# Graph neural network: edge aggregation, adjacency build, and six propagation rounds

A Trainium2 kernel in raw Bass, and a series of changes to it. Each change is traced through the code, then its result is given.

Two passes over the edges build one-hot matrices on ACT and products on DVE, and PE scatters them into PSUM sums, while GpSimd adds edge entries into the interleaved matrix `both` by indirect DMA. Round 0 then streams `both` as 50 half-blocks through the four slots of `big`: PE multiplies each half by columns held in the eight slots of `zring`, ACT copies out the odd values and DVE the even ones. ACT stores those copies to `adj_w` and `adj_c` from staging buffers, except that nine blocks of the first matrix stay in `kept`. Rounds 1 and 2 reuse the first matrix and rounds 3 to 5 the second, with 16 blocks streamed and nine in `kept`. Semaphores counting loads, copies, stores, matmuls and column refills order the five queues.

## The inputs

The reference program's inputs, by name, type and shape:

~~~text
x: float32 [3125, 32]
src: int32 [100000]
dst: int32 [100000]
edge_attr_3: float32 [100000, 3]
edge_attr_32: float32 [100000, 32]
edge_weight: float32 [100000]
L0_gnn_u: float32 [1, 8]
L0_gnn_W1: float32 [128, 64]
L0_gnn_b1: float32 [128]
L0_gnn_gamma: float32 [128]
L0_gnn_beta: float32 [128]
L0_gnn_W2: float32 [32, 128]
L0_gnn_b2: float32 [32]
L1_gnn_w1: float32 [1, 64]
L1_gnn_b1: float32 [64]
L1_gnn_w2: float32 [64, 384]
L1_gnn_b2: float32 [384]
L3_gnn_gammas: float32 [3, 32]
L3_gnn_betas: float32 [3, 32]
~~~

## The kernel

This version passes the check below. Parts that the changes do not touch are left out, as marked.

~~~python
from contextlib import ExitStack
from math import sqrt
import concourse.bass as bass
from concourse import mybir
ALU = mybir.AluOpType
ACT = mybir.ActivationFunctionType
F32 = mybir.dt.float32
BF16 = mybir.dt.bfloat16
I32 = mybir.dt.int32
AX = mybir.AxisListType.X
P = 128
NODES, EDGES, FEAT = 3125, 100000, 32
NA = -(-NODES // P)
NP = NA * P
LAST = NODES - (NA - 1) * P
CH = -(-EDGES // (16 * P)) * 16
STEPS = CH // 4
PAIRS = CH // 2
PARTS = (2, 4)
HI = [-(-NA // n) for n in PARTS]
A_LO = 13
KEPT = 9
RING = NA - KEPT
HID0, HID1 = 128, 64
MSG = 34
ROW = 96
ZERO_PIECES = 20
HALF = NP // 2
FIRST = 150
BEHIND = 3
ORDER0 = [*range(RING // 2), *range(RING // 2 + KEPT, NA), *range(RING // 2, RING // 2 + KEPT)]
NCOL = [(n, min(512, NP - n)) for n in range(0, NP, 512)]
EPS = 1e-5
ALPHA = 0.9
BIG = NP * NP
def ds(start, size):
    if isinstance(start, int):
        return slice(start, start + size)
    return bass.ds(start, size)
def gnn_program(nc, x_in, src_in, dst_in, srcT_in, dstT_in, ea3_in, ea32_in, ew_in, ewT_in,
                w1T_in, b1_in, gamma_in, beta_in, w2T_in, b2_in, l1w1_in, l1b1_in, l1w2_in, l1b2_in,
                gam3_in, bet3_in, out):
    with ExitStack() as ctx:
        def sb(name, shape, dt=F32):
            return ctx.enter_context(nc.sbuf_tensor(name, shape, dt))
        def sem(name):
            return ctx.enter_context(nc.semaphore(name))
        both = nc.dram_tensor("both", [BIG + 2 * P, 2], F32, kind="Internal").ap()
        adj_w = nc.dram_tensor("adj_w", [NP, NP], F32, kind="Internal").ap()
        adj_c = nc.dram_tensor("adj_c", [NP, NP], F32, kind="Internal").ap()
        keys_dram = nc.dram_tensor("keys_dram", [CH, P], F32, kind="Internal").ap()
        feat_dram = nc.dram_tensor("feat_dram", [NP, ROW], F32, kind="Internal").ap()
# ... lines 53 to 61 left out
        valid = sb("valid", [P, NA])
        kept = sb("kept", [P, KEPT, NP])
        kept_all = kept[:, :, :].rearrange("p k n -> p (k n)")
        placed = [0]
        def edge(*dims, dt=F32, parts=P):
            n = 1
            for d in dims:
                n *= d
            words = n // 2 if dt == BF16 else n
            lo = placed[0]
            placed[0] += words
            assert placed[0] <= KEPT * NP
            v = kept_all[0:parts, lo:lo + words]
            if dt != F32:
                v = v.bitcast(dt)
            if len(dims) == 1:
                return v
            names = ["d%d" % i for i in range(len(dims))]
            return v.rearrange("p (%s) -> p %s" % (" ".join(names), " ".join(names)), **dict(zip(names, dims)))
        src_i = edge(CH, dt=I32)
        dst_i = edge(CH, dt=I32)
# ... lines 83 to 129 left out
        fsum = sb("fsum", [P, 6, FEAT])
        bnst = sb("bnst", [P, len(NCOL), 6])
        bnagg = sb("bnagg", [P, 6])
        zring = sb("zring", [P, 8, FEAT])
        big = sb("big", [P, 4, NP])
        zeros = big[:, 0, :]
        table = big[:, 0, 0:NA * ROW].rearrange("p (a r) -> p a r", a=NA)
        cat = big[:, 1, 0:NA * 64].rearrange("p (a r) -> p a r", a=NA)
        catT = big[0:64, 2, :]
        actT = big[:, 3, :]
        rel = big[:, 1, 0:CH * 3].rearrange("p (c i) -> p c i", i=3)
        rlen = big[:, 3, 2 * CH:3 * CH]
        rinv = big[:, 3, 3 * CH:4 * CH]
        rings = big[:, 1:3, :].rearrange("p s n -> p (s n)")
        dist2 = rings[:, 0:4 * 512].rearrange("p (k n) -> p k n", k=4)
        onehot = rings[:, 4 * 512:12 * 512].rearrange("p (q k n) -> p q k n", q=2, k=4)
        rel2 = big[:, 2, 0:CH * 3].rearrange("p (c i) -> p c i", i=3)
        tmp_i = big[:, 3, 0:CH].bitcast(I32)
        wrest = big[:, 3, CH:2 * CH]
        prod_all = prod[:, :, :, :].rearrange("p q k n -> p (q k n)")
        stage_c = prod_all[:, 0:2 * HALF].rearrange("p (t n) -> p t n", t=2)
        stage_w = kept[:, KEPT - 1, :].rearrange("p (t n) -> p t n", t=2)
        srcT = prod_all[0:112, 0:7 * P].bitcast(I32)
        dstT = prod_all[0:112, 7 * P:14 * P].bitcast(I32)
        keyT = prod_all[0:112, 14 * P:21 * P]
        normT = big[:, 1, :]
        aggT = prod_all[:, 0:NP]
        ps = ctx.enter_context(nc.psum_tensor("ps", [P, 8, 512], F32))
        s_in = {n: sem("in_" + n) for n in ("idx", "idxT", "rel", "w", "x", "wts")}
        s_const = sem("const")
        s_zero = sem("zeros_set")
        s_zeroed = sem("adj_zeroed")
        s_keyT = sem("keyT_ready")
        s_keysd = sem("keys_in_dram")
        s_dve = sem("dve_chain")
        s_edge = sem("edge_data_ready")
        s_rlen2 = sem("rel_sq_ready")
        s_rlen = sem("rel_len_ready")
        s_krow = [sem(f"keyrow{q}") for q in range(2)]
        s_attr = [sem(f"attr{q}") for q in range(2)]
        s_wrow = [sem(f"wrow{q}") for q in range(2)]
        s_gath = [sem(f"gath{q}") for q in range(2)]
# ... lines 172 to 194 left out
        s_std = sem("std_ready")
        s_cat = sem("cat_ready")
        s_catT = sem("catT_in_psum")
        s_catTc = sem("catT_copied")
        s_h0 = sem("hidden0_in_psum")
        s_act0 = sem("act0_ready")
        s_norm = sem("norm0_ready")
        s_out0 = sem("out0_in_psum")
        s_w2 = sem("w2mix_ready")
        s_table = sem("table_ready")
        s_feat = sem("feat_in_dram")
        s_z = sem("z_ready")
        s_zr = sem("zring_ready")
        s_blk = [sem(f"adj_block{q}") for q in range(4)]
        s_kept = sem("kept_blocks")
        s_mm = sem("block_used")
        s_half = sem("first_half_used")
        s_ld = [sem(f"half{q}_loaded") for q in range(4)]
        s_wcp = sem("w_half_copied")
        s_ccp = sem("c_half_copied")
        s_wout = [sem(f"w_half{q}_stored") for q in range(2)]
        s_cout = [sem(f"c_half{q}_stored") for q in range(2)]
        s_aggc = sem("agg_copied")
        s_agga = sem("agg_copied_act")
        s_turn = sem("agg_turned")
        s_fs = sem("feature_sums")
        s_fsp = sem("feature_sums_in_psum")
        s_fin = sem("result_ready")
        s_out = sem("out_stored")
        def steps(eng, body):
            for s in range(2):
                body(s, s, 0)
            with eng.Fori(1, STEPS // 2 - 1) as t:
                for q in range(2):
                    body(t * 2 + q, q, t)
            for s in range(STEPS - 2, STEPS):
                body(s, s % 2, s // 2)
        def first(s, n=2):
            return isinstance(s, int) and s < n
        def is_last(s, n=1):
            return isinstance(s, int) and s >= STEPS - n
        def part_sums(n, part, width, rows=None):
            per_bank = PARTS[n] // 2
            c0 = part % per_bank * HI[n] * width
            return ps[:, part // per_bank, c0:c0 + (HI[n] if rows is None else rows) * width]
        block = ctx.enter_context(nc.Block())
        @block.sync
        def _(sp):
# ... lines 243 to 260 left out
            def load_keys(d, q):
                if not first(d):
                    sp.wait_ge(s_gap, 2 * (d - 1))
                row = keys_dram[ds(2 * d, 2), :].rearrange("(o c) p -> o (c p)", o=1)
                sp.dma_start(keyrow[:, q, :], row.broadcast_to([P, 2 * P])).then_inc(s_krow[q], 16)
            def load0(s, q, t):
                load_keys(s, q)
                if not first(s):
                    sp.wait_ge(s_prod[0], 4 * (s - 1))
                sp.dma_start(attr[:, q, :, :].rearrange("p k f -> p (k f)"),
                             ea32_in[:, ds(s * (4 * FEAT), 4 * FEAT)]).then_inc(s_attr[q], 16)
# ... lines 272 to 274 left out
            def load1(s, q, t):
                load_keys(s + STEPS, q)
                if not first(s):
                    sp.wait_ge(s_hid, s - 1)
                row = ewT_in[ds(4 * s, 4), :].rearrange("(o c) p -> o (c p)", o=1)
                sp.dma_start(wrow[:, q, :], row.broadcast_to([HID1, 4 * P])).then_inc(s_wrow[q], 16)
            steps(sp, load1)
            sp.wait_ge(s_add, 32 * PAIRS)
            sp.wait_ge(s_feat, 16)
            sp.wait_ge(s_sum[1], CH)
            pairs_of = both[0:BIG, :].rearrange("(s d) o -> s (d o)", d=NP)
            for j in range(2 * NA):
                i, half = j // 2, j % 2
                m = ORDER0[i]
                if j >= 4:
                    sp.wait_ge(s_mm if half else s_half, i - 1)
                    sp.wait_ge(s_wcp, j - 3)
                    sp.wait_ge(s_ccp, j - 3)
                sp.dma_start(big[:, j % 4, :],
                             pairs_of[m * P:(m + 1) * P, half * NP:(half + 1) * NP]).then_inc(s_ld[j % 4], 16)
            sp.wait_ge(s_half, NA)
            sp.wait_ge(s_mm, NA)
            sp.wait_ge(s_wcp, 2 * NA)
            sp.wait_ge(s_ccp, 2 * NA)
            for t in range(2):
                sp.wait_ge(s_wout[t], 16 * RING)
            def load_round(r, adj):
                for i in range(RING):
                    if i >= 12:
                        sp.wait_ge(s_mm, r * NA + (i + KEPT - 3))
                    elif i >= 4 or not first(r):
                        sp.wait_ge(s_mm, r * NA + (i - 3))
                    m = i if i < RING // 2 else i + KEPT
                    sp.dma_start(big[:, i % 4, :], adj[m * P:(m + 1) * P, :]).then_inc(s_blk[i % 4], 16)
            load_round(1, adj_w)
            load_round(2, adj_w)
            for t in range(2):
                sp.wait_ge(s_cout[t], 16 * NA)
            sp.wait_ge(s_mm, 2 * NA + RING // 2 + KEPT)
            for c in range(KEPT):
                m = RING // 2 + c
                sp.dma_start(kept[:, c, :], adj_c[m * P:(m + 1) * P, :]).then_inc(s_kept, 16)
            with sp.Fori(3, 6) as r:
                load_round(r, adj_c)
            sp.wait_ge(s_fin, 1)
            sp.dma_start(out[0:(NA - 1) * P, :].rearrange("(a b) f -> b a f", b=P),
                         x[:, 0:NA - 1, :]).then_inc(s_out, 16)
            sp.dma_start(out[(NA - 1) * P:NODES, :], x[0:LAST, NA - 1, :]).then_inc(s_out, 16)
            sp.wait_ge(s_out, 32)
        @block.gpsimd
        def _(pool):
            pool.memset(zeros, 0.0).then_inc(s_zero, 1)
            pool.memset(ident[:, :], 0.0).then_inc(s_const, 1)
            pool.memset(earlier[:, :], 1.0).then_inc(s_const, 1)
            pool.memset(valid[:, :], 1.0).then_inc(s_const, 1)
            pool.wait_ge(s_const, 3)
            pool.affine_select(out=ident[:, :], in_=ident[:, :], compare_op=ALU.not_equal, fill=1.0,
                               base=0, pattern=[[-1, P]], channel_multiplier=1).then_inc(s_const, 1)
# ... lines 333 to 336 left out
            pool.iota(iota_b[:, :], [[1, PARTS[1] * P]], base=0, channel_multiplier=0,
                      allow_small_or_imprecise_dtypes=True).then_inc(s_const, 1)
            pool.iota(iota_a[:, :], [[1, HI[0]]], base=0, channel_multiplier=0,
                      allow_small_or_imprecise_dtypes=True).then_inc(s_const, 1)
            pool.iota(spare[:, :], [[P, 2]], base=BIG, channel_multiplier=1,
                      allow_small_or_imprecise_dtypes=True).then_inc(s_const, 1)
            last_entry = pool.to_reg(BIG + 2 * P - 1)
            last_node = pool.to_reg(NP - 1)
            def add_pair(d):
                pool.wait_ge(s_idx, d + 1)
                if d:
                    pool.wait_ge(s_add, 32 * d)
                for j in range(2):
                    pool.indirect_dma_start(both,
                                            bass.IndirectOffsetOnAxis(ap=sc_idx[:, 2 * d + j:2 * d + j + 1], axis=0),
                                            sc_val[:, d, j, :], None, bounds_check=last_entry,
                                            compute_op=ALU.add).then_inc(s_add, 16)
            def gather(s, ks):
                if s >= 2:
                    pool.wait_ge(s_terms, 2 * (s - 1))
                for k in ks:
                    pool.indirect_dma_start(gath[:, s % 2, k, :], None, feat_dram,
                                            bass.IndirectOffsetOnAxis(ap=src_i[:, 4 * s + k:4 * s + k + 1], axis=0),
                                            bounds_check=last_node).then_inc(s_gath[s % 2], 16)
# ... lines 361 to 376 left out
        def _(act):
            act.wait_ge(s_zero, 1)
            act.wait_ge(s_keysd, 16)
            act.dma_start(both[BIG:BIG + 2 * P, :].rearrange("(p c) o -> p (c o)", p=P),
                          zeros[:, 0:4]).then_inc(s_zeroed, 16)
            def zero_piece(t, half):
                lo = half * (BIG // 2)
                act.dma_start(both[ds(t * (BIG // ZERO_PIECES // 2) + lo, BIG // ZERO_PIECES // 2), :]
                              .rearrange("(p i c) o -> p i (c o)", p=P, i=2),
                              zeros[:, 0:BIG // ZERO_PIECES // P // 2].unsqueeze(1)
                              .broadcast_to([P, 2, BIG // ZERO_PIECES // P // 2])).then_inc(s_zeroed, 16)
            for t in range(2):
                for half in range(2):
                    zero_piece(t, half)
            ln = [0]
            def std():
                ln[0] += 1
                act.wait_ge(s_var, ln[0])
                act.activation(st[:, 3, :], st[:, 2, :], ACT.Sqrt).then_inc(s_std, 1)
# ... lines 396 to 399 left out
            def compare(d, q):
                act.wait_ge(s_krow[q], d * 8 - q * 8 + 16)
                if not first(d, 1):
                    act.wait_ge(s_same, d)
                for i in range(2):
                    act.activation(key_gap[:, i, :], keyrow[:, q, :], ACT.Square, scale=-1.0,
                                   bias=key[:, ds(2 * d + i, 1)]).then_inc(s_gap, 1)
                act.wait_ge(s_gap, 2 * d + 2)
                if not first(d):
                    act.wait_ge(s_ded, d - 1)
                act.activation(same[:, q, :, :], key_gap[:, :, :], ACT.Relu, scale=-1.0,
                               bias=1.0).then_inc(s_same, 1)
            def onehots(n, s, q, bcol):
                wide = PARTS[n] * P
                if not first(s, 1):
                    act.wait_ge(s_oh[n], s)
                for k in range(4):
                    act.activation(dist2[:, k, 0:wide], iota_b[:, 0:wide], ACT.Square, scale=-1.0,
                                   bias=bcol[:, ds(4 * s + k, 1)]).then_inc(s_dist[n], 1)
                act.wait_ge(s_dist[n], 4 * (s + 1))
                if not first(s):
                    act.wait_ge(s_sum[n], 4 * (s - 1))
                act.activation(onehot[:, q, :, 0:wide], dist2[:, :, 0:wide], ACT.Relu, scale=-1.0,
                               bias=1.0).then_inc(s_oh[n], 1)
            act.wait_ge(s_edge, 1)
            def phase0(s, q, t):
                compare(s, q)
                onehots(0, s, q, b_src)
# ... lines 428 to 433 left out
            with act.Fori(ZERO_PIECES - 1, STEPS // 2) as t:
                for q in range(2):
                    phase0(t * 2 + q, q, t)
            for n, (c0, w) in enumerate(NCOL):
                act.wait_ge(s_h0, n + 1)
                act.activation(actT[:, c0:c0 + w], ps[:, 6 + n % 2, 0:w], ACT.Relu,
                               bias=b1[:, 0:1]).then_inc(s_act0, 1)
            act.wait_ge(s_var, 2)
# ... lines 442 to 444 left out
            def phase1(s, q, t):
                compare(s + STEPS, q)
                act.wait_ge(s_wrow[q], 16 * (t + 1))
                if not first(s):
                    act.wait_ge(s_rad, 2 * (s - 1))
                act.activation(hidT[0:HID1, q, :], wrow[:, q, :], ACT.Relu, scale=l1w1[:, 0:1],
                               bias=l1b1[:, 0:1]).then_inc(s_hid, 1)
                if not first(s):
                    act.wait_ge(s_prod[1], 4 * (s - 1))
                act.activation(res[:, q, :, 40:41], wt[:, ds(4 * s, 4)].unsqueeze(2), ACT.Copy).then_inc(s_wcol, 1)
                onehots(1, s, q, b_dst)
            steps(act, phase1)
            std()
            ln[0] += 1
            act.wait_ge(s_var, ln[0])
            act.activation(dinv[:, :, :], dinv[:, :, :], ACT.Sqrt).then_inc(s_std, 1)
            def group_z(g):
                act.activation(zring[:, 4 * (g % 2):4 * (g % 2) + 4, :], zn[:, ORDER0[4 * g]:ORDER0[4 * g] + 4, :],
                               ACT.Copy).then_inc(s_zr, 1)
            act.wait_ge(s_z, 1)
            group_z(0)
            group_z(1)
            for j in range(2 * NA):
                i, half, t = j // 2, j % 2, j % 2
                m = ORDER0[i]
                act.wait_ge(s_ld[j % 4], 16 * (j // 4 + 1))
                if i < RING and j >= 2:
                    act.wait_ge(s_wout[t], 16 * (j // 2))
                w_to = stage_w[:, t, :] if i < RING else kept[:, i - RING, half * HALF:(half + 1) * HALF]
                if i == NA - 1:
                    act.wait_ge(s_wout[t], 16 * RING)
                act.activation(w_to, big[:, j % 4, :].rearrange("p (n o) -> p n o", o=2)[:, :, 1],
                               ACT.Copy).then_inc(s_wcp, 1)
                if i < RING:
                    act.wait_ge(s_wcp, j + 1)
                    act.dma_start(adj_w[m * P:(m + 1) * P, half * HALF:(half + 1) * HALF],
                                  stage_w[:, t, :]).then_inc(s_wout[t], 16)
                act.wait_ge(s_ccp, j + 1)
                act.dma_start(adj_c[m * P:(m + 1) * P, half * HALF:(half + 1) * HALF],
                              stage_c[:, t, :]).then_inc(s_cout[t], 16)
                if half and i % 4 == 3:
                    act.wait_ge(s_half, i + 1)
                    act.wait_ge(s_mm, i + 1)
                    if i < 19:
                        group_z(i // 4 + 2)
                    elif i == 19:
                        act.activation(zring[:, 0:1, :], zn[:, ORDER0[NA - 1]:ORDER0[NA - 1] + 1, :],
                                       ACT.Copy).then_inc(s_zr, 1)
            def copy_sums(r):
                act.wait_ge(s_mm, NA * (r + 1))
                if r == 0:
                    act.wait_ge(s_half, NA)
                for n in (1, 3, 5, 6):
                    c0, w = NCOL[n]
                    act.activation(aggT[:, c0:c0 + w], ps[:, n, 0:w], ACT.Copy).then_inc(s_agga, 1)
            for t in range(2):
                act.wait_ge(s_cout[t], 16 * NA)
            copy_sums(0)
            for r in range(1, 6):
                act.wait_ge(s_z, r + 1)
                def copy_z(i, half):
                    if not first(i, 1):
                        act.wait_ge(s_mm, NA * r + 8 * i + 4 * half - 4)
                    act.activation(zring[:, 4 * half:4 * half + 4, :], zn[:, ds(8 * i + 4 * half, 4), :],
                                   ACT.Copy).then_inc(s_zr, 1)
                copy_z(0, 0)
                copy_z(0, 1)
                with act.Fori(1, NA // 8) as i:
                    copy_z(i, 0)
                    copy_z(i, 1)
                act.wait_ge(s_mm, NA * r + 20)
                act.activation(zring[:, 0:1, :], zn[:, NA - 1:NA, :], ACT.Copy).then_inc(s_zr, 1)
                copy_sums(r)
                if r == 2:
                    std()
                if r >= 3:
                    act.wait_ge(s_var, 4 + r)
                    act.activation(fsum[:, 3, :], fsum[:, 2, :], ACT.Sqrt).then_inc(s_std, 1)
        @block.tensor
        def _(pe):
            def open_banks(banks):
                for n in banks:
                    mm = pe.matmul(ps[:, n, :], zero_bf[:, 0:P], zero_bf[:, :], start=True, stop=True,
                                   skip_group_check=True)
                return mm
            def merge(d, q):
                pe.wait_ge(s_tri, d + 1)
                if not first(d):
                    pe.wait_ge(s_idx, d - 1)
                o = ps[:, 2 + q, 0:14].rearrange("p (j v) -> p j v", j=2)
                for j in range(2):
                    pe.matmul(o[:, j, 0:1], same_tri[:, q, j, :], ones_bf[:, :], start=(j == 0), stop=False,
                              skip_group_check=True)
                    for i in range(2):
                        lo = 0 if (i, j) == (0, 1) else 1
                        mm = pe.matmul(o[:, j, lo:7], same[:, q, i, j * P:(j + 1) * P],
                                       wparts[:, ds(2 * d + i, 1), lo:7].rearrange("p c v -> p (c v)"),
                                       start=False, stop=(i == 1), skip_group_check=True)
                mm.then_inc(s_ded, 1)
            def scatter(n, s, q, k, width):
                pe.wait_ge(s_oh[n], s + 1)
                pe.wait_ge(s_prod[n], 4 * s + k + 1)
                for part in range(PARTS[n]):
                    mm = pe.matmul(part_sums(n, part, width), onehot[:, q, k, part * P:(part + 1) * P],
                                   prod[:, q, k, 0:HI[n] * width], start=False, stop=False, skip_group_check=True)
                mm.then_inc(s_sum[n], 1)
            pe.wait_ge(s_open, 1)
            open_banks(range(2))
            pe.wait_ge(s_edge, 1)
            def phase0(s, q, t):
                merge(s, q)
                for k in range(4):
                    scatter(0, s, q, k, FEAT)
            steps(pe, phase0)
            pe.wait_ge(s_cat, 1)
            for g in range(len(NCOL)):
                if g >= 2:
                    pe.wait_ge(s_catTc, g - 1)
                for a in range(4 * g, min(4 * g + 4, NA)):
                    mm = pe.transpose(ps[0:64, 4 + g % 2, (a % 4) * P:(a % 4 + 1) * P], cat[:, a, :], ident[:, :])
                mm.then_inc(s_catT, 1)
            for n, (c0, w) in enumerate(NCOL):
                pe.wait_ge(s_catTc, n + 1)
                if n >= 2:
                    pe.wait_ge(s_act0, n - 1)
                pe.matmul(ps[:, 6 + n % 2, 0:w], w1T[:, :], catT[:, c0:c0 + w], start=True,
                          stop=True).then_inc(s_h0, 1)
            open_banks(range(2))
            pe.wait_ge(s_norm, 1)
            for a in range(NA):
                bank, col = (4, a) if a < A_LO else (5, a - A_LO)
                mm = pe.matmul(ps[:, bank, col * FEAT:(col + 1) * FEAT], normT[:, a * P:(a + 1) * P], w2T[:, :],
                               start=True, stop=True)
            mm.then_inc(s_out0, 1)
            def radial(s, q, g):
                pe.wait_ge(s_hid, s + 1)
                if not first(s, 1):
                    pe.wait_ge(s_terms, 2 * s - 1 + g)
                for k in (2 * g, 2 * g + 1):
                    mm = pe.matmul(ps[:, 4 + k, 0:384], hidT[:, q, k * P:(k + 1) * P], w2mix[:, :],
                                   start=True, stop=True)
                mm.then_inc(s_rad, 1)
            pe.wait_ge(s_table, 1)
            radial(0, 0, 0)
            radial(0, 0, 1)
            def phase1(s, q, t):
                merge(s + STEPS, q)
                if not is_last(s):
                    for g in range(2):
                        radial(s + 1, 1 - q, g)
                for k in range(4):
                    scatter(1, s, q, k, MSG)
            steps(pe, phase1)
            def spmm_round(r, norm):
                pe.wait_ge(s_z, r + 1)
                def block_times_z(m, values):
                    pe.wait_ge(s_zr, r * 7 + (m // 4 + 1))
                    g = 32 * (m % 4)
                    for n, (c0, w) in enumerate(NCOL):
                        mm = pe.matmul(ps[g:g + 32, n, 0:w], zring[:, m % 8, :], values[:, c0:c0 + w],
                                       start=(m < 4), stop=(m >= NA - 4), skip_group_check=True)
                    mm.then_inc(s_mm, 1)
                def ring_block(i):
                    m = i if i < RING // 2 else i + KEPT
                    pe.wait_ge(s_blk[i % 4], (r - 1) * (RING // 4 * 16) + (i // 4 + 1) * 16)
                    block_times_z(m, big[:, i % 4, :])
                for i in range(RING // 2):
                    ring_block(i)
                if norm:
                    pe.wait_ge(s_kept, 16 * KEPT)
                else:
                    pe.wait_ge(s_wcp, 2 * NA)
                for c in range(KEPT):
                    block_times_z(RING // 2 + c, kept[:, c, :])
                for i in range(RING // 2, RING):
                    ring_block(i)
                turn(r)
                if norm:
                    for i in range(2):
                        pe.wait_ge(s_fs, r * 2 - 6 + i + 1)
                        pe.matmul(ps[:, 1, i * FEAT:(i + 1) * FEAT], ones_f[:, :], fsum[:, 0, :],
                                  start=True, stop=True).then_inc(s_fsp, 1)
            def turn(r):
                for a in range(NA):
                    if a in (0, 8, 16):
                        pe.wait_ge(s_aggc, r * 3 + (a // 8 + 1))
                    if a in (4, 12, 20, 24):
                        pe.wait_ge(s_agga, r * 4 + {4: 1, 12: 2, 20: 3, 24: 4}[a])
                    bank, col = (7, a) if a < 16 else (0, a - 16)
                    mm = pe.matmul(ps[:, bank, col * FEAT:(col + 1) * FEAT], aggT[:, a * P:(a + 1) * P],
                                   stack_id[:, :], start=True, stop=True)
                mm.then_inc(s_turn, 1)
            pieces = ([(0, 512, 0, 0), (512, 512, 1, 0), (1024, 512, 2, 0), (1536, 64, 3, 0)],
                      [(0, 448, 3, 64), (448, 512, 4, 0), (960, 512, 5, 0), (1472, 128, 6, 0)])
            pe.wait_ge(s_z, 1)
            for j in range(2 * NA):
                i, half = j // 2, j % 2
                pe.wait_ge(s_zr, i // 4 + 1)
                pe.wait_ge(s_ld[j % 4], 16 * (j // 4 + 1))
                g = 32 * (i % 4)
                values = big[:, j % 4, :].rearrange("p (n o) -> p n o", o=2)
                for c0, w, bank, col in pieces[half]:
                    mm = pe.matmul(ps[g:g + 32, bank, col:col + w], zring[:, i % 8, :], values[:, c0:c0 + w, 1],
                                   start=(i < 4 and (bank != 3 or not half)), stop=(i >= NA - 4),
                                   skip_group_check=True)
                mm.then_inc(s_mm if half else s_half, 1)
            turn(0)
            with pe.Fori(1, 3) as r:
                spmm_round(r, False)
            with pe.Fori(3, 6) as r:
                spmm_round(r, True)
        @block.vector
        def _(dve):
            chain = [0]
            def link(ins):
                chain[0] += 1
                ins.then_inc(s_dve, 1)
                dve.wait_ge(s_dve, chain[0])
            def over_f(t):
                return t.unsqueeze(2).broadcast_to([P, NA, FEAT])
            def over_a(t):
                return t.unsqueeze(1).broadcast_to([P, NA, FEAT])
            V = nc.vector
            jobs = [0]
            def std():
                jobs[0] += 1
                dve.wait_ge(s_std, jobs[0])
            def layernorm():
                link(V.tensor_reduce(st[:, 0, :], x[:, :, :], AX, ALU.add))
                link(V.tensor_scalar(st[:, 1, :], st[:, 0, :], 1.0 / FEAT, None, ALU.mult))
                link(V.tensor_tensor(cen[:, :, :], x[:, :, :], over_f(st[:, 1, :]), ALU.subtract))
                link(V.tensor_tensor(sq[:, :, :], cen[:, :, :], cen[:, :, :], ALU.mult))
                link(V.tensor_reduce(st[:, 0, :], sq[:, :, :], AX, ALU.add))
                V.tensor_scalar(st[:, 2, :], st[:, 0, :], 1.0 / FEAT, EPS, ALU.mult, ALU.add).then_inc(s_var, 1)
                std()
                link(V.reciprocal(st[:, 1, :], st[:, 3, :]))
                link(V.tensor_tensor(sq[:, :, :], cen[:, :, :], over_f(st[:, 1, :]), ALU.mult))
                link(V.tensor_scalar(h[:, :, :], sq[:, :, :], 0.0, None, ALU.max))
# ... lines 683 to 726 left out
            def mark_earlier(d, q):
                dve.wait_ge(s_same, d + 1)
                if not first(d):
                    dve.wait_ge(s_ded, d - 1)
                within = same[:, q, :, :].rearrange("p i (j e) -> p (i j) e", j=2)[:, 0:4:3, :]
                V.tensor_tensor(same_tri[:, q, :, :], within, earlier[:, :].unsqueeze(1).broadcast_to([P, 2, P]),
                                ALU.mult).then_inc(s_tri, 1)
            def entries(d, q):
                dve.wait_ge(s_ded, d + 1)
                if not first(d, 1):
                    dve.wait_ge(s_idx, d)
                m = ps[:, 2 + q, 0:14].rearrange("p (j v) -> p j v", j=2)
                V.tensor_reduce(sc_val[:, ds(d, 1), :, :].rearrange("p d j v -> p (d j) v"),
                                m[:, :, 1:7].rearrange("p j (v i) -> p j v i", i=3), AX, ALU.add)
                V.scalar_tensor_tensor(out=offs[:, :], in0=m[:, :, 0], scalar=0.0, in1=to_spare[:, ds(2 * d, 2)],
                                       op0=ALU.is_gt, op1=ALU.mult).then_inc(s_offs, 1)
            def entry_places(d):
                dve.wait_ge(s_offs, d + 1)
                V.tensor_tensor(sc_idx[:, ds(2 * d, 2)], offs[:, :], key[:, ds(2 * d, 2)],
                                ALU.add).then_inc(s_idx, 1)
            def products(n, s, q, k, acol, rows, width):
                if not first(s):
                    dve.wait_ge(s_sum[n], 4 * s - 8 + k + 1)
                V.scalar_tensor_tensor(
                    out=prod[:, q, k, 0:HI[n] * width].rearrange("p (a m) -> p a m", a=HI[n]),
                    in0=iota_a[:, 0:HI[n]].unsqueeze(2).broadcast_to([P, HI[n], width]),
                    scalar=acol[:, ds(4 * s + k, 1)], in1=rows.unsqueeze(1).broadcast_to([P, HI[n], width]),
                    op0=ALU.is_equal, op1=ALU.mult).then_inc(s_prod[n], 1)
            def phase0(s, q, t):
                mark_earlier(s, q)
                dve.wait_ge(s_attr[q], 16 * (t + 1))
                for k in range(4):
                    products(0, s, q, k, a_src, attr[:, q, k, :], FEAT)
                    if k == 2:
                        entries(s, q)
                entry_places(s)
# ... lines 763 to 766 left out
            for part in range(PARTS[0]):
                rows = len(range(part, NA, PARTS[0]))
                ins = V.tensor_copy(cat[:, part:NA:PARTS[0], 32:64],
                                    part_sums(0, part, FEAT, rows).rearrange("p (a f) -> p a f", f=FEAT))
            ins.then_inc(s_cat, 1)
            link(V.tensor_tensor(x[:, :, :], x[:, :, :], over_a(b2b[:, :]), ALU.add))
            for g, (c0, w) in enumerate(NCOL):
                dve.wait_ge(s_catT, g + 1)
                V.tensor_copy(catT[:, c0:c0 + w], ps[0:64, 4 + g % 2, 0:w]).then_inc(s_catTc, 1)
            for n, (c0, w) in enumerate(NCOL):
                dve.wait_ge(s_act0, n + 1)
                ins = V.bn_stats(bnst[:, n, :], actT[:, c0:min(c0 + w, NODES)])
            link(ins)
            link(V.bn_aggr(bnagg[:, 0:2], bnst[:, :, :]))
# ... lines 781 to 789 left out
            Q = w2mix[:, 0:256].rearrange("h (o x) -> h o x", o=16)
            AB = w2mix[:, 256:384].rearrange("h (u x) -> h u x", u=8)
# ... lines 792 to 800 left out
            for a0, a1, bank in ((0, A_LO, 4), (A_LO, NA, 5)):
                ins = V.tensor_tensor(x[:, a0:a1, :], x[:, a0:a1, :],
                                      ps[:, bank, 0:(a1 - a0) * 32].rearrange("p (a f) -> p a f", f=32), ALU.add)
            link(ins)
            layernorm()
# ... lines 806 to 811 left out
            def phase1(s, q, t):
                dve.wait_ge(s_gath[q], 64 * (t + 1))
                F = gath[:, q, :, :].rearrange("p k (t c) -> p k t c", c=16)
# ... lines 815 to 827 left out
                for g in range(2):
                    dve.wait_ge(s_rad, 2 * s + g + 1)
                    T = terms[:, g, :, :]
                    V.tensor_tensor(T[:, :, 0:256].rearrange("p k (o x) -> p k o x", o=16),
                                    ps[:, 4 + 2 * g:6 + 2 * g, 0:256].rearrange("p k (o x) -> p k o x", o=16),
                                    F[:, 2 * g:2 * g + 2, 0, :].unsqueeze(2).broadcast_to([P, 2, 16, 16]), ALU.mult)
                    for k in range(2):
                        ins = V.tensor_tensor(
                            T[:, k, 256:640].rearrange("p (u i x) -> p u i x", u=8, i=3),
                            ps[:, 4 + 2 * g + k, 256:384].rearrange("p (u x) -> p u x", u=8)
                            .unsqueeze(2).broadcast_to([P, 8, 3, 16]),
                            F[:, 2 * g + k, 1:4, :].unsqueeze(1).broadcast_to([P, 8, 3, 16]), ALU.mult)
# ... lines 840 to 861 left out
            for part in range(PARTS[1]):
                rows = len(range(part, NA, PARTS[1]))
                acc = part_sums(1, part, MSG, rows).rearrange("p (a m) -> p a m", m=MSG)
                mine = slice(part, NA, PARTS[1])
                V.tensor_tensor(x[:, mine, :], x[:, mine, :], acc[:, :, 0:32], ALU.add)
                ins = V.tensor_copy(deg[:, mine, :], acc[:, :, 32:34])
            link(ins)
            layernorm()
            V.tensor_scalar(dinv[:, 0, :], deg[:, :, 0], 1.2e-35, None, ALU.max)
            V.tensor_scalar(dinv[:, 1, :], deg[:, :, 1], 1.0, None, ALU.add).then_inc(s_var, 1)
            std()
            link(V.reciprocal(dinv[:, :, :], dinv[:, :, :]))
            link(V.scalar_tensor_tensor(out=dinv[:, 0, :], in0=deg[:, :, 0], scalar=0.0, in1=dinv[:, 0, :],
                                        op0=ALU.is_gt, op1=ALU.mult))
            link(V.tensor_tensor(dinv[:, 1, :], dinv[:, 1, :], valid[:, :], ALU.mult))
            turned = ((0, 16, 7), (16, NA, 0))
            def part(a0, a1, bank):
                return ps[:, bank, 0:(a1 - a0) * FEAT].rearrange("p (a f) -> p a f", f=FEAT)
            def copy_sums(r):
                dve.wait_ge(s_mm, NA * (r + 1))
                for n in (0, 2, 4):
                    V.tensor_copy(aggT[:, n * 512:(n + 1) * 512], ps[:, n, :]).then_inc(s_aggc, 1)
                dve.wait_ge(s_turn, r + 1)
            V.tensor_tensor(zn[:, :, :], h[:, :, :], over_f(dinv[:, 0, :]), ALU.mult).then_inc(s_z, 1)
            link(V.tensor_scalar(cen[:, :, :], h[:, :, :], 1.0 - ALPHA, None, ALU.mult))
            for j in range(2 * NA):
                t = j % 2
                dve.wait_ge(s_ld[j % 4], 16 * (j // 4 + 1))
                if j >= 2:
                    dve.wait_ge(s_cout[t], 16 * (j // 2))
                V.tensor_copy(stage_c[:, t, :],
                              big[:, j % 4, :].rearrange("p (n o) -> p n o", o=2)[:, :, 0]).then_inc(s_ccp, 1)
            for t in range(2):
                dve.wait_ge(s_cout[t], 16 * NA)
            dve.wait_ge(s_half, NA)
            for r in range(3):
                copy_sums(r)
                for a0, a1, bank in turned:
                    ins = V.tensor_tensor(sq[:, a0:a1, :], part(a0, a1, bank),
                                          dinv[:, 0, a0:a1].unsqueeze(2).broadcast_to([P, a1 - a0, FEAT]), ALU.mult)
                link(ins)
                link(V.scalar_tensor_tensor(out=h[:, :, :], in0=sq[:, :, :], scalar=ALPHA, in1=cen[:, :, :],
                                            op0=ALU.mult, op1=ALU.add))
                link(V.tensor_scalar(h[:, :, :], h[:, :, :], 0.0, 1.0, ALU.max, ALU.min))
                if r < 2:
                    V.tensor_tensor(zn[:, :, :], h[:, :, :], over_f(dinv[:, 0, :]), ALU.mult).then_inc(s_z, 1)
            link(V.tensor_tensor(x[:, :, :], x[:, :, :], h[:, :, :], ALU.add))
            layernorm()
            V.tensor_tensor(zn[:, :, :], h[:, :, :], over_f(dinv[:, 1, :]), ALU.mult).then_inc(s_z, 1)
            def over_nodes(i, r, src):
                V.tensor_reduce(fsum[:, 0, :], src.rearrange("p a f -> p f a"), AX, ALU.add).then_inc(s_fs, 1)
                dve.wait_ge(s_fsp, 2 * (r - 3) + i + 1)
                return ps[:, 1, i * FEAT:(i + 1) * FEAT]
            for r in range(3, 6):
                copy_sums(r)
# ... lines 917 to 935 left out
_INS = [("x", (NP, FEAT)), ("src", (P, CH)), ("dst", (P, CH)), ("srcT", (112, 7 * P)), ("dstT", (112, 7 * P)),
# ... lines 937 to 940 left out
def kernel(**inputs):
# ... lines 942 to 945 left out
    def padded(a, rows, fill):
        return _np.concatenate([a, _np.full((rows - a.shape[0],) + a.shape[1:], fill, a.dtype)])
    src, dst = (padded(i[k], CH * P, NP - 1).reshape(P, CH) for k in ("src", "dst"))
    w = padded(i["edge_weight"], CH * P, 0).reshape(P, CH)
# ... lines 950 to 962 left out
    for name, shape in _INS:
        a = _np.ascontiguousarray(data[name].reshape(shape))
        arrays[f"in_{name}"] = a
        args.append(nc.dram_tensor(f"in_{name}", shape, mybir.dt.from_np(a.dtype), kind="ExternalInput").ap())
    args.append(nc.dram_tensor("out_0", (NODES, FEAT), F32, kind="ExternalOutput").ap())
    gnn_program(nc, *args)
    r = _run(nc, [arrays], core_ids=[0])
    return r.results[0]["out_0"]
~~~

## The check

Each version is built for the chip and then run in the instruction-level simulator with its race detector on. The run must end, and the outputs must be finite and agree with the reference within bounds. A version can fail by a data race (a PSUM bank conflict among them), a semaphore race, a deadlock, NaN or inf, wrong values, a read of memory that it has not written, or a refusal by the build. The simulator fills memory that was never written with NaN and refuses most reads of bytes that still belong to an earlier tile.

## Change 1, to the kernel above

~~~diff
--- before.py
+++ after.py
@@ -485,9 +485,9 @@
                 if half and i % 4 == 3:
                     act.wait_ge(s_half, i + 1)
                     act.wait_ge(s_mm, i + 1)
-                    if i < 19:
+                    if i < 15:
                         group_z(i // 4 + 2)
-                    elif i == 19:
+                    elif i == 15:
                         act.activation(zring[:, 0:1, :], zn[:, ORDER0[NA - 1]:ORDER0[NA - 1] + 1, :],
                                        ACT.Copy).then_inc(s_zr, 1)
             def copy_sums(r):
~~~

The change lowers, from 19 to 15, the bound and the equality on `i` that decide when the ACT loop calls `group_z` and when it copies the last single column into `zring`. Two things are to be checked: whether each `zring` slot holds the column of `zn` that the first-round matmul on block `i` needs, and whether `s_zr` reaches every count for which the tensor engine waits.

PE reads `zring[:, i % 8, :]` for index `i`, and `ORDER0` maps indices 16 to 24 to columns 8 to 16. ACT fills groups 0 and 1 before its loop, then groups 2, 3 and 4 after `i` = 3, 7 and 11. Group 4 puts columns 8 to 11 into slots 0 to 3 and brings `s_zr` to 5. At `i` = 15 ACT now copies column 16 into slot 0, waiting only for `s_half` and `s_mm` at 16, which cover indices 0 to 15. Index 16 reads slot 0 and its wait, `pe.wait_ge(s_zr, i // 4 + 1)`, asks for 5, already reached. Its loads ask `s_wcp` and `s_ccp` for at most 30, reached before that copy. Nothing orders the write of slot 0 against this read.

The count of `s_zr` ends at 2 + 3 + 1 = 6, while index 24 waits for 7. PE would stop there, with ACT in `copy_sums(0)` waiting for `s_mm` at 25. Indices 20 to 23 would also find columns 21 to 24. Both faults lie behind index 16, so the race on `zring` is met first.

Verdict: it fails with a data race.

Result: the version failed with a data race.

~~~text
RaceCondition: Single-core race (core 0)
WRITE(zring) without proper synchronization with prior op READ(zring) which is PE instruction #8037, but this WRITE is only synchronized with PE instructions through #8029.
Prior Instruction I-5310 :  PE Matmult out=[dt.float32@ps_set+3072:[[4096, 32], [1, 128]]] in=[dt.float32@big_set+6145:[[12800, 128], [2, 128]], dt.float32@zring_set:[[256, 128], [1, 32]]] start_tensor_calc=False stop_tensor_calc=False tile_size=(128, 32) tile_position=(0, 0)  update:S[block_used]++1
Current Instruction I-4151 : ACT Activation wait:S[block_used]>=16 out=[dt.float32@zring_set:[[256, 128], [1, 32]]] in=[dt.float32@zn_set+512:[[800, 128], [1, 32]], 0, 1, 0] func=ActivationFunctionType.Copy  update:S[zring_ready]++1
~~~

## Change 2, to the kernel above

~~~diff
--- before.py
+++ after.py
@@ -292,7 +292,6 @@
                     sp.wait_ge(s_ccp, j - 3)
                 sp.dma_start(big[:, j % 4, :],
                              pairs_of[m * P:(m + 1) * P, half * NP:(half + 1) * NP]).then_inc(s_ld[j % 4], 16)
-            sp.wait_ge(s_half, NA)
             sp.wait_ge(s_mm, NA)
             sp.wait_ge(s_wcp, 2 * NA)
             sp.wait_ge(s_ccp, 2 * NA)
@@ -492,8 +491,6 @@
                                        ACT.Copy).then_inc(s_zr, 1)
             def copy_sums(r):
                 act.wait_ge(s_mm, NA * (r + 1))
-                if r == 0:
-                    act.wait_ge(s_half, NA)
                 for n in (1, 3, 5, 6):
                     c0, w = NCOL[n]
                     act.activation(aggT[:, c0:c0 + w], ps[:, n, 0:w], ACT.Copy).then_inc(s_agga, 1)
@@ -893,7 +890,6 @@
                               big[:, j % 4, :].rearrange("p (n o) -> p n o", o=2)[:, :, 0]).then_inc(s_ccp, 1)
             for t in range(2):
                 dve.wait_ge(s_cout[t], 16 * NA)
-            dve.wait_ge(s_half, NA)
             for r in range(3):
                 copy_sums(r)
                 for a0, a1, bank in turned:
~~~

The change removes the waits for `s_half` to reach `NA` on the sync, scalar and vector queues, leaving the waits on `s_mm`. Two things are to be checked: whether `s_mm` at `NA` implies that the first-half matmuls have finished reading `big` before `load_round` refills it, and whether it implies that their sums in `ps` are complete before both `copy_sums` functions read them.

The last matmul of each half-block carries `mm.then_inc(s_mm if half else s_half, 1)`, and `j` visits half 0 of an index before half 1. `s_mm` therefore reaches 25 on the final matmul of `j` = 49, issued behind all 25 first halves. The Trainium skill's page "TensorE: Matmul & The Clock Gate" states that matmuls start and complete in program order. First halves sit in slots 0 and 2 of `big`, last used by `j` = 48 and 46. Both reads are finished when `sp.wait_ge(s_mm, NA)` passes, and the kept waits for 50 on `s_wcp` and `s_ccp` cover the ACT and DVE readers before `load_round(1, adj_w)` writes.

First halves add into banks 0 to 2 and columns 0 to 63 of bank 3; second halves use the rest of bank 3 and banks 4 to 6. In round 0 each `copy_sums` waits for `s_mm` at `NA * (r + 1)` = 25. The last first-half sums come from `j` = 48, ahead of the matmul that gives count 25, so all seven banks are complete when DVE reads 0, 2, 4 and ACT reads 1, 3, 5, 6.

Verdict: it passes the check.

Result: the version passed the check.

## Change 3, to the kernel above

This one passes the check and is taken as given; a later change starts from it.

~~~diff
--- before.py
+++ after.py
@@ -28,6 +28,14 @@
 HALF = NP // 2
 FIRST = 150
 BEHIND = 3
+WSTAGE, CSTAGE = 6, 6
+TO_PROD = 2 * (RING + KEPT - 4)
+def c_slot(j):
+    if j < TO_PROD:
+        return j % CSTAGE, j // CSTAGE
+    return CSTAGE + j % 2, (j - TO_PROD) // 2
+C_STORED = [sum(c_slot(j)[0] == t for j in range(2 * NA)) for t in range(CSTAGE + 2)]
+W_STORED = [len(range(t, 2 * RING, WSTAGE)) for t in range(WSTAGE)]
 ORDER0 = [*range(RING // 2), *range(RING // 2 + KEPT, NA), *range(RING // 2, RING // 2 + KEPT)]
 NCOL = [(n, min(512, NP - n)) for n in range(0, NP, 512)]
 EPS = 1e-5
~~~

## Change 4, on top of change 3

~~~diff
--- before.py
+++ after.py
@@ -155,8 +155,10 @@
         tmp_i = big[:, 3, 0:CH].bitcast(I32)
         wrest = big[:, 3, CH:2 * CH]
         prod_all = prod[:, :, :, :].rearrange("p q k n -> p (q k n)")
-        stage_c = prod_all[:, 0:2 * HALF].rearrange("p (t n) -> p t n", t=2)
-        stage_w = kept[:, KEPT - 1, :].rearrange("p (t n) -> p t n", t=2)
+        stages = kept[:, :, :].rearrange("p k (t n) -> p (k t) n", t=2)
+        stage_w = stages[:, 0:WSTAGE, :]
+        stage_c = [stages[:, 2 * KEPT - 8 + t, :] for t in range(CSTAGE)]
+        stage_c += [prod_all[:, t * HALF:(t + 1) * HALF] for t in range(2)]
         srcT = prod_all[0:112, 0:7 * P].bitcast(I32)
         dstT = prod_all[0:112, 7 * P:14 * P].bitcast(I32)
         keyT = prod_all[0:112, 14 * P:21 * P]
@@ -220,8 +222,8 @@
         s_ld = [sem(f"half{q}_loaded") for q in range(4)]
         s_wcp = sem("w_half_copied")
         s_ccp = sem("c_half_copied")
-        s_wout = [sem(f"w_half{q}_stored") for q in range(2)]
-        s_cout = [sem(f"c_half{q}_stored") for q in range(2)]
+        s_wout = [sem(f"w_half{q}_stored") for q in range(WSTAGE)]
+        s_cout = [sem(f"c_half{q}_stored") for q in range(CSTAGE + 2)]
         s_aggc = sem("agg_copied")
         s_agga = sem("agg_copied_act")
         s_turn = sem("agg_turned")
@@ -304,8 +306,8 @@
             sp.wait_ge(s_mm, NA)
             sp.wait_ge(s_wcp, 2 * NA)
             sp.wait_ge(s_ccp, 2 * NA)
-            for t in range(2):
-                sp.wait_ge(s_wout[t], 16 * RING)
+            for t in range(WSTAGE):
+                sp.wait_ge(s_wout[t], 16 * W_STORED[t])
             def load_round(r, adj):
                 for i in range(RING):
                     if i >= 12:
@@ -486,10 +488,11 @@
                 if i < RING:
                     act.wait_ge(s_wcp, j + 1)
                     act.dma_start(adj_w[m * P:(m + 1) * P, half * HALF:(half + 1) * HALF],
-                                  stage_w[:, t, :]).then_inc(s_wout[t], 16)
+                                  w_to).then_inc(s_wout[t], 16)
                 act.wait_ge(s_ccp, j + 1)
+                c_at = c_slot(j)[0]
                 act.dma_start(adj_c[m * P:(m + 1) * P, half * HALF:(half + 1) * HALF],
-                              stage_c[:, t, :]).then_inc(s_cout[t], 16)
+                              stage_c[c_at]).then_inc(s_cout[c_at], 16)
                 if half and i % 4 == 3:
                     act.wait_ge(s_half, i + 1)
                     act.wait_ge(s_mm, i + 1)
@@ -505,8 +508,8 @@
                 for n in (1, 3, 5, 6):
                     c0, w = NCOL[n]
                     act.activation(aggT[:, c0:c0 + w], ps[:, n, 0:w], ACT.Copy).then_inc(s_agga, 1)
-            for t in range(2):
-                act.wait_ge(s_cout[t], 16 * NA)
+            for t in range(CSTAGE, CSTAGE + 2):
+                act.wait_ge(s_cout[t], 16 * C_STORED[t])
             copy_sums(0)
             for r in range(1, 6):
                 act.wait_ge(s_z, r + 1)
@@ -605,27 +608,31 @@
             steps(pe, phase1)
             def spmm_round(r, norm):
                 pe.wait_ge(s_z, r + 1)
-                def block_times_z(m, values):
-                    pe.wait_ge(s_zr, r * 7 + (m // 4 + 1))
-                    g = 32 * (m % 4)
+                def blocks_times_z(blocks):
+                    pe.wait_ge(s_zr, r * 7 + (blocks[-1][0] // 4 + 1))
                     for n, (c0, w) in enumerate(NCOL):
-                        mm = pe.matmul(ps[g:g + 32, n, 0:w], zring[:, m % 8, :], values[:, c0:c0 + w],
-                                       start=(m < 4), stop=(m >= NA - 4), skip_group_check=True)
-                    mm.then_inc(s_mm, 1)
-                def ring_block(i):
-                    m = i if i < RING // 2 else i + KEPT
-                    pe.wait_ge(s_blk[i % 4], (r - 1) * (RING // 4 * 16) + (i // 4 + 1) * 16)
-                    block_times_z(m, big[:, i % 4, :])
-                for i in range(RING // 2):
-                    ring_block(i)
+                        for m, values in blocks:
+                            g = 32 * (m % 4)
+                            mm = pe.matmul(ps[g:g + 32, n, 0:w], zring[:, m % 8, :], values[:, c0:c0 + w],
+                                           start=(m < 4), stop=(m >= NA - 4), skip_group_check=True)
+                            if n == len(NCOL) - 1:
+                                mm.then_inc(s_mm, 1)
+                def ring_blocks(first_i):
+                    blocks = []
+                    for i in (first_i, first_i + 1):
+                        pe.wait_ge(s_blk[i % 4], (r - 1) * (RING // 4 * 16) + (i // 4 + 1) * 16)
+                        blocks.append((i if i < RING // 2 else i + KEPT, big[:, i % 4, :]))
+                    blocks_times_z(blocks)
+                for i in range(0, RING // 2, 2):
+                    ring_blocks(i)
                 if norm:
                     pe.wait_ge(s_kept, 16 * KEPT)
                 else:
                     pe.wait_ge(s_wcp, 2 * NA)
-                for c in range(KEPT):
-                    block_times_z(RING // 2 + c, kept[:, c, :])
-                for i in range(RING // 2, RING):
-                    ring_block(i)
+                for c in range(0, KEPT, 3):
+                    blocks_times_z([(RING // 2 + c + k, kept[:, c + k, :]) for k in range(3)])
+                for i in range(RING // 2, RING, 2):
+                    ring_blocks(i)
                 turn(r)
                 if norm:
                     for i in range(2):
@@ -893,14 +900,14 @@
             V.tensor_tensor(zn[:, :, :], h[:, :, :], over_f(dinv[:, 0, :]), ALU.mult).then_inc(s_z, 1)
             link(V.tensor_scalar(cen[:, :, :], h[:, :, :], 1.0 - ALPHA, None, ALU.mult))
             for j in range(2 * NA):
-                t = j % 2
+                t, before = c_slot(j)
                 dve.wait_ge(s_ld[j % 4], 16 * (j // 4 + 1))
-                if j >= 2:
-                    dve.wait_ge(s_cout[t], 16 * (j // 2))
-                V.tensor_copy(stage_c[:, t, :],
+                if before:
+                    dve.wait_ge(s_cout[t], 16 * before)
+                V.tensor_copy(stage_c[t],
                               big[:, j % 4, :].rearrange("p (n o) -> p n o", o=2)[:, :, 0]).then_inc(s_ccp, 1)
-            for t in range(2):
-                dve.wait_ge(s_cout[t], 16 * NA)
+            for t in range(CSTAGE, CSTAGE + 2):
+                dve.wait_ge(s_cout[t], 16 * C_STORED[t])
             dve.wait_ge(s_half, NA)
             for r in range(3):
                 copy_sums(r)
~~~

The change stages halves in more slots, placed in `kept` and `prod`, with a store semaphore per slot, and has `spmm_round` multiply two or three blocks bank by bank. Two things are to be checked: whether every count awaited on `s_wout` and `s_cout` is reached by the stores issued, and whether stores from `stage_w` and `stage_c` finish before ACT copies final values over those parts of `kept`.

ACT's loop still sets `t` to `j % 2`, so its 32 `adj_w` stores use only `s_wout[0]` and `s_wout[1]`, 16 each. SP now waits on six semaphores, and `s_wout[2]` must reach 16 * 5 = 80 but stays at 0. `s_cout[0]` gets 7 stores, 112, while SP's unchanged wait asks for `16 * NA` = 400. Both would block SP for good. They stand behind SP's wait for `s_wcp` at 50, so ACT first runs its copies to `j` = 49.

`stage_w` slot 0 is now the first half of `kept[:, 0, :]`. The store of `j` = 30 reads it and raises `s_wout[0]` to 256. At `j` = 32, `i` is 16 and `w_to` is `kept[:, 0, 0:1600]`, the same bytes. ACT's last wait on `s_wout[0]`, at `j` = 30, was for 240; the guard `i < RING` skips index 16 and `if i == NA - 1` fires only at 24. By the Trainium skill's page "DMA: Bandwidth & Descriptors", only the full semaphore increment shows a DMA done. ACT overwrites `kept` while that store can still be reading it.

Verdict: it fails with a data race.

Result: the version failed with a data race.

~~~text
RaceCondition: Single-core race (core 0)
WRITE(kept) without proper synchronization with prior op READ(kept) that updates w_half0_stored to 256, but this WRITE only waited on w_half0_stored >= 240. The prior op is SDMA packets on HWDGE queue of Activation (qActDynamicHW) engines 0,1,2,3,4,5,6,7,8,9,10,11,12,13,14,15 (#101 on engine 0).
Prior Instruction I-4143 : ACT DMACopy wait:S[w_half_copied]>=31 out=[dt.float32@adj_w_set+9830400:[[3200, 128], [1, 1600]]] in=[dt.float32@kept_set:[[28800, 128], [1, 1600]]] queue=qActDynamicHW mode=Copy oob_is_err=True cce_op=AluOpType.bypass single_packet=False ant_dge_precooked=True  update:S[w_half0_stored]+=16
[cut]
~~~

## Change 5, on top of change 2

~~~diff
--- before.py
+++ after.py
@@ -482,11 +482,10 @@
                 act.dma_start(adj_c[m * P:(m + 1) * P, half * HALF:(half + 1) * HALF],
                               stage_c[:, t, :]).then_inc(s_cout[t], 16)
                 if half and i % 4 == 3:
-                    act.wait_ge(s_half, i + 1)
                     act.wait_ge(s_mm, i + 1)
-                    if i < 19:
+                    if i < 15:
                         group_z(i // 4 + 2)
-                    elif i == 19:
+                    elif i == 15:
                         act.activation(zring[:, 0:1, :], zn[:, ORDER0[NA - 1]:ORDER0[NA - 1] + 1, :],
                                        ACT.Copy).then_inc(s_zr, 1)
             def copy_sums(r):
~~~

The change drops ACT's wait on `s_half` before refilling `zring` and lowers from 19 to 15 the values of `i` that choose between `group_z` and the single-column copy. Two things are to be checked: whether `s_mm` alone covers both halves' reads of the `zring` slots being refilled, and whether the refills supply every column and every `s_zr` count that the first-round matmuls need.

`s_mm` is raised by the last matmul of half 1, which PE issues after half 0 of the same index. Matmuls complete in program order, as the Trainium skill's page "TensorE: Matmul & The Clock Gate" states, so `act.wait_ge(s_mm, i + 1)` alone covers both halves' reads of `zring` through index `i`. Dropping the `s_half` wait loses no ordering.

The refills after `i` = 3, 7 and 11 load groups 2, 3 and 4. The last puts columns 8 to 11 into slots 0 to 3 for indices 16 to 19, with `s_zr` at 5. After `i` = 15 ACT writes column 16 into slot 0, having waited for `s_mm` at 16, the end of index 15. PE's index 16 reads that slot after a wait for `s_zr` at 16 // 4 + 1 = 5, so its matmuls are free to run as ACT writes. That is a race on `zring`.

The total of `s_zr` is 6 where index 24 waits for 7, and columns 12 to 15 are not loaded in round 0. PE meets those faults only from index 20 on, after the unordered access at 16.

Verdict: it fails with a data race.

Result: the version failed with a data race.

~~~text
RaceCondition: Single-core race (core 0)
WRITE(zring) without proper synchronization with prior op READ(zring) which is PE instruction #8037, but this WRITE is only synchronized with PE instructions through #8029.
Prior Instruction I-5302 :  PE Matmult out=[dt.float32@ps_set+3072:[[4096, 32], [1, 128]]] in=[dt.float32@big_set+6145:[[12800, 128], [2, 128]], dt.float32@zring_set:[[256, 128], [1, 32]]] start_tensor_calc=False stop_tensor_calc=False tile_size=(128, 32) tile_position=(0, 0)  update:S[block_used]++1
Current Instruction I-4146 : ACT Activation wait:S[block_used]>=16 out=[dt.float32@zring_set:[[256, 128], [1, 32]]] in=[dt.float32@zn_set+512:[[800, 128], [1, 32]], 0, 1, 0] func=ActivationFunctionType.Copy  update:S[zring_ready]++1
~~~
